# A change to a kernel

A Trainium2 kernel in raw Bass. Each change is traced through the code before it is run; then its result is given, and at the end why.

## The inputs

From the reference program:

~~~python
kernel_name = 'mk_flamingo_gated_d1_seqx_r4_e96f7a'
~~~

The reference program's inputs, by name, type and shape:

~~~text
x: float32 [16, 256, 256]
ctx_1024: float32 [16, 256, 256]
mask_BxSxS2_if1: int32 [16, 256, 256]
g_xattn: float32 [1]
g_ffn: float32 [1]
L0_xattn_Wq: float32 [256, 256]
L0_xattn_bq: float32 [256]
L0_xattn_Wk: float32 [256, 256]
L0_xattn_bk: float32 [256]
L0_xattn_Wv: float32 [256, 256]
L0_xattn_bv: float32 [256]
L0_xattn_Wo: float32 [256, 256]
L0_xattn_bo: float32 [256]
L0_ffn_rhs: float32 [256, 256]
~~~

## The kernel

This version passes the check below. Parts that the changes do not touch are left out, as marked.

~~~python
import numpy as np
import concourse.bass as bass
from concourse import mybir
from contextlib import ExitStack
F32 = mybir.dt.float32
F32R = mybir.dt.float32r
BF16 = mybir.dt.bfloat16
I32 = mybir.dt.int32
ACT = mybir.ActivationFunctionType
ALU = mybir.AluOpType
AXX = mybir.AxisListType.X
B, S, D, H = 16, 256, 256, 16
R = D // H
P = 128
T = S // P
DH = D // P
RING = 3
STACK = 4 * R
ZERO_TO = 96
# ... lines 20 to 26 stand in the diff
QMAX = 127.0
AMIN = 1e-12
MAGIC = 1.5 * 2.0 ** 23
NEG = -(2.0 ** 60)
SCALE = 1.0 / float(np.sqrt(R))
def build(nc, x, ctx, mask, g_x, g_f, wq, bq, wk, bk, wv, bv, wo, bo, rhs, out, den_scratch):
    with ExitStack() as stack:
        def sb(name, shape, dt=F32):
            return stack.enter_context(nc.sbuf_tensor(name, shape, dt))
# ... lines 36 to 39 left out
        ident = sb("ident", [P, P])
        neg_ident = sb("neg_ident", [P, T, T, P], BF16)
        ones = sb("ones", [P, P])
        neg_magic = sb("neg_magic", [P, 1])
# ... lines 44 to 48 left out
        q_bias = sb("q_bias", [P, 2])
# ... lines 50 to 55 left out
        gates = sb("gates", [P, 2])
        gate_row = sb("gate_row", [1, 2])
        x_in = sb("x_in", [P, T, D])
        ctx_in = sb("ctx_in", [P, T, D])
# ... lines 60 to 68 left out
        ct = sb("ct", [P, DH, S])
        q_hi = sb("q_hi", [P, 2, S], F32R)
        q_lo = sb("q_lo", [P, 2, S], F32R)
        k_hi = sb("k_hi", [P, 2, S], F32R)
        k_lo = sb("k_lo", [P, 2, S], F32R)
        qs = [sb(f"q_stack{i}", [P, H, S], F32R) for i in range(RING)]
        ks = [sb(f"k_stack{i}", [P, H, S], F32R) for i in range(RING)]
        va = [sb(f"v_ones{i}", [P, T, H, R + 1]) for i in range(RING)]
        zeros = [sb(f"mask_zero{i}", [P, T, S], BF16) for i in range(RING)]
        any_zero = sb("any_zero", [P, RING])
        flag = sb("flag", [1, 1])
        flag_each = sb("flag_each", [1, RING])
        neg_max = sb("neg_max", [P, T, H])
        max_row = sb("max_row", [H, S], F32R)
        probs = sb("probs", [P, PROBS, T, S])
        attn_strips = sb("attn_strips", [P, H // G, S])
        x_all = sb("x_all", [P, B, T, D])
        attn_t = sb("attn_t", [P, 2, S])
        den = sb("den", [64, 64])
        den_inv = sb("den_inv", [64, 64])
        den_all = sb("den_all", [P, 2, S])
        x2 = sb("x2", [P, T, D])
        stats2 = sb("stats2", [P, T, 6])
        moments2 = sb("moments2", [P, T, 2])
        var_eps2 = sb("var_eps2", [P, T])
        neg_mean2 = sb("neg_mean2", [P, T])
# ... lines 95 to 97 left out
        amax = sb("amax", [P, T])
        row_scale = sb("row_scale", [P, T])
        row_inv = sb("row_inv", [P, T])
        y_q = sb("y_q", [P, DH, S], BF16)
        res = sb("res", [P, T, D])
        s1 = [pb(f"s1_{i}", [P, T, S]) for i in range(S1_BANKS)]
        s2 = [pb(f"s2_{i}", [P, T, S]) for i in range(2)]
        pv = pb("pv", [P, 2, S])
        work_a = pb("work_a", [P, 2, S])
        work_c = pb("work_c", [P, 2, S])
# ... lines 108 to 111 left out
        WQ, WK, WV, WO, WR, WOP, RT = range(7)
# ... lines 113 to 122 left out
        sm = {n: sem(n) for n in names}
        q_stacked = [sem(f"q_stacked{i}") for i in range(RING)]
# ... lines 125 to 129 left out
        def count(b, per, plus=0):
            k, c = b
            return k * (RING * per) + (c * per + plus)
        def bank(b, h):
            return (b[1] * H + h) % S1_BANKS
        def late(b, n):
            return (b[0], b[1] + n)
        def ring(b):
            return b[1] % RING
        def turn(b, per):
            return b[0] * per + (b[1] // RING + 1) * per
        def index(b):
            return b[0] * RING + b[1]
        def first(b):
            return isinstance(b[0], int) and b[0] * RING + b[1] == 0
# ... lines 145 to 157 left out
        def plain(engine):
            engine.wait_ge(sm["weights_loaded"], 80)
        def held(engine, value):
            return value if isinstance(value, int) else engine.snap(value)
        def live(b):
            return not is_static(b) or 0 <= index(b) < B
        block = stack.enter_context(nc.Block())
        @block.sync
        def _(sp):
# ... lines 167 to 172 left out
            def dram(a, b):
                return a[bass.ds(index(b), 1)].rearrange("a (t p) d -> p (a t) d", p=P)
            def load_x(b):
                plain(sp)
                if not first(b):
                    sp.wait_ge(sm["xb_ready"], count(b, 1))
                sp.dma_start(x_in[:], dram(x, b)).then_inc(sm["x_loaded"], 16)
            def load_ctx(b):
                plain(sp)
                if not first(b):
                    sp.wait_ge(sm["ctx_transposed"], count(b, 1))
                sp.dma_start(ctx_in[:], dram(ctx, b)).then_inc(sm["ctx_loaded"], 16)
            def load_mask(b):
                plain(sp)
                if not first(b):
                    sp.wait_ge(sm["mask_flagged"], count(b, 1))
                sp.dma_start(mask_in[:], dram(mask, b)).then_inc(sm["mask_loaded"], 16)
            def stack_parts(dst, order, hi, lo, done):
                for n, part in enumerate(order):
                    sp.dma_start(dst[n * R:(n + 1) * R, :, :].bitcast(F32), (lo if part else hi)[:].bitcast(F32)).then_inc(done, 16)
            def step(i):
                e, a, c, f = late(i, 3), late(i, 2), late(i, -1), late(i, -2)
                if live(a):
# ... lines 196 to 219 stand in the diff
                    sp.dma_start(den_scratch[:, :, :].rearrange("j g s -> (j g s)").rearrange("(p q) -> p q", q=64),
                                 den_inv[:]).then_inc(sm["den_stored"], 16)
                    sp.wait_ge(sm["den_stored"], count(c, 16, 16))
                    for j in range(G):
# ... lines 224 to 235 stand in the diff
                    sp.dma_start(part[STACK:ZERO_TO].bitcast(F32),
                                 res[0:ZERO_TO - STACK, 0:1].to_broadcast([ZERO_TO - STACK, H, S])).then_inc(sm["stacks_filled"], 16)
                sp.dma_start(ks[i][SHIFT_ROW:KROWS].bitcast(F32),
                             res[0:1, 1:2].to_broadcast([1, H, S])).then_inc(sm["stacks_filled"], 16)
            load_x((0, 0))
            load_ctx((0, 0))
            load_mask((0, 0))
            run(sp, step)
            sp.wait_ge(sm["out_stored"], 16 * B)
        @block.gpsimd
        def _(pool):
            pool.memset(ones[:], 1.0).then_inc(sm["pool_prep"], 1)
            pool.memset(ident[:], 0.0).then_inc(sm["pool_prep"], 1)
            pool.memset(neg_half[:], -0.5).then_inc(sm["pool_prep"], 1)
            pool.memset(neg_magic[:], -MAGIC).then_inc(sm["pool_prep"], 1)
            pool.memset(any_zero[:], 0.0).then_inc(sm["pool_prep"], 1)
            pool.memset(neg_ident[:], 0.0).then_inc(sm["pool_prep"], 1)
            pool.wait_ge(sm["pool_prep"], 6)
            pool.affine_select(out=ident[:], in_=ident[:], compare_op=ALU.not_equal, fill=1.0, base=0,
                               pattern=[[-1, P]], channel_multiplier=1).then_inc(sm["pool_prep"], 1)
            pool.wait_ge(sm["pool_prep"], 7)
            for t in range(T):
                pool.tensor_scalar(neg_ident[:, t, t], ident[:], NEG, 0.0, ALU.mult, ALU.add).then_inc(sm["const_ready"], 1)
            for i in range(RING):
                pool.memset(va[i][:, :, :, R:R + 1], 1.0).then_inc(sm["const_ready"], 1)
            def step(i):
                e, c, f = late(i, 3), late(i, -1), late(i, -2)
                if live(f):
                    if not first(f):
                        pool.wait_ge(sm["y_transposed"], count(f, 1))
                    pool.wait_ge(sm["ln2_ready"], count(f, 2, 2))
                    pool.tensor_tensor(rstd2[:], var_eps2[:], neg_half[:], ALU.pow).then_inc(sm["rstd2_done"], 1)
                    one = held(pool, count(f, 1, 1))
                    pool.wait_ge(sm["rstd2_done"], one)
                    pool.tensor_tensor(shift2[:], neg_mean2[:], rstd2[:], ALU.mult).then_inc(sm["shift2_done"], 1)
                    plain(pool)
                    pool.wait_ge(sm["shift2_done"], one)
# ... lines 273 to 278 stand in the diff
                    pool.wait_ge(sm["ln_ready"], count(e, 2, 2))
                    pool.tensor_tensor(rstd[:], var_eps[:], neg_half[:], ALU.pow).then_inc(sm["rstd_done"], 1)
                    one = held(pool, count(e, 1, 1))
                    pool.wait_ge(sm["rstd_done"], one)
                    pool.tensor_tensor(shift[:], neg_mean[:], rstd[:], ALU.mult).then_inc(sm["shift_done"], 1)
                    plain(pool)
                    pool.wait_ge(sm["shift_done"], one)
                    for t in range(T):
                        pool.tensor_scalar(xn[:, t], x_in[:, t], rstd[:, t:t + 1], shift[:, t:t + 1],
                                           ALU.mult, ALU.add).then_inc(sm["xn_ready"], 1)
                    if first(e):
                        pool.wait_ge(sm["dve_prep"], DVE_PREP_ALL)
                    for t in range(T):
                        ins = pool.tensor_tensor(x_all[:, bass.ds(index(e), 1), t, :], x_in[:, t:t + 1],
                                                 out_bias[:].rearrange("p (a d) -> p a d", a=1), ALU.add)
                    ins.then_inc(sm["xb_ready"], 1)
# ... lines 295 to 304 stand in the diff
            def evacuate_heads(dst, src):
                for d in range(DH):
                    for hf in range(2):
                        act.activation(dst[:, d, hf].rearrange("p (r h) -> p r h", h=H // 2),
                                       src[:, d].rearrange("p (h f r) -> p f r h", f=2, r=R)[:, hf],
                                       ACT.Copy).then_inc(sm["act_prep"], 1)
            act.wait_ge(sm["pe_prep"], 1)
            evacuate_heads(wq_t, s2[0])
            evacuate_heads(wk_t, s2[1])
            act.activation(wv_t[:], s1[0][:], ACT.Copy).then_inc(sm["act_prep"], 1)
            act.activation(wo_t[:], s1[1][:], ACT.Copy).then_inc(sm["act_prep"], 1)
            act.activation(q_bias[:], work_c[:, 0, 0:2], ACT.Copy).then_inc(sm["act_prep"], 1)
            act.activation(k_bias[:], work_c[:, 0, 2:4], ACT.Copy).then_inc(sm["act_prep"], 1)
            act.activation(v_bias[:], work_c[:, 0, 4:6], ACT.Copy).then_inc(sm["act_prep"], 1)
            act.activation(gates[:], work_c[:, 0, 6:8], ACT.Tanh).then_inc(sm["act_prep"], 1)
            act.wait_ge(sm["pe_prep"], 2)
            act.wait_ge(sm["pool_prep"], 6)
            act.activation(rhs_q[:], work_a[:], ACT.Identity, bias=neg_magic[:, 0:1]).then_inc(sm["act_prep"], 1)
            def step(i):
                e, a, m, b, c, f = late(i, 3), late(i, 2), late(i, 1), i, late(i, -1), late(i, -2)
                def exp_head(h):
                    act.wait_ge(sm["s2_done"], count(b, H, h + 1))
                    if h % G == 0 and (h >= PROBS or not first(b)):
                        act.wait_ge(sm["pv_done"], count(b, 4, (h - PROBS) // G + 1))
                    act.activation(probs[:, h % PROBS], s2[h % 2][:], ACT.Exp, scale=SCALE).then_inc(sm["probs_ready"], 1)
                def strips(b, g):
# ... lines 331 to 337 stand in the diff
                    if not first(a):
                        act.wait_ge(stacked[ring(late(a, -1))], turn(late(a, -1), 64))
# ... lines 340 to 383 stand in the diff
                        act.activation(max_row[:], work_a[0:H, 0, :], ACT.Copy).then_inc(sm["max_row_ready"], 1)
                        act.wait_ge(sm["max_row_ready"], count(m, 1, 1))
                        act.dma_start(qs[ring(m)][SHIFT_ROW:KROWS, :, :].bitcast(F32),
# ... lines 387 to 392 stand in the diff
            dve.memset(res[:, 0], 0.0).then_inc(sm["dve_prep"], 1)
            dve.memset(res[:, 1], 1.0).then_inc(sm["dve_prep"], 1)
            dve.memset(pv[:], 0.0).then_inc(sm["dve_prep"], 1)
            dve.wait_ge(sm["weights_loaded"], 80)
            dve.wait_ge(sm["rows_loaded"], 96)
            for t in range(T):
                for j in range(G):
                    dve.tensor_copy(
                        w_in[:, WOP, t, 64 * j:64 * j + 64].rearrange("p (r g) -> p r g", g=G),
                        w_in[:, WO, t].rearrange("p (g j r) -> p j r g", g=G, j=G)[:, j]).then_inc(sm["dve_prep"], 1)
            for n in range(2):
                for hf in range(2):
                    dve.tensor_copy(ordered[n][:, hf * P:(hf + 1) * P].rearrange("p (r h) -> p r h", r=R),
                                    rows[n].rearrange("p (h f r) -> p f r h", f=2, r=R)[:, hf]).then_inc(sm["dve_prep"], 1)
            for j in range(G):
                dve.tensor_copy(ordered[2][:, 64 * j:64 * j + 64].rearrange("p (r g) -> p r g", g=G),
                                rows[2].rearrange("p (g j r) -> p j r g", g=G, j=G)[:, j]).then_inc(sm["dve_prep"], 1)
            dve.wait_ge(sm["pe_prep"], 1)
            dve.tensor_reduce(rhs_amax[:, 0], s1[2][:], AXX, ALU.max, apply_absolute_value=True).then_inc(sm["dve_prep"], 1)
            dve.wait_ge(sm["dve_prep"], DVE_PREP_PERM + 1)
            dve.tensor_scalar(rhs_amax[:, 1], rhs_amax[:, 0], AMIN, 1.0 / QMAX, ALU.max, ALU.mult).then_inc(sm["dve_prep"], 1)
            dve.wait_ge(sm["dve_prep"], DVE_PREP_PERM + 2)
            dve.reciprocal(rhs_amax[:, 2], rhs_amax[:, 1]).then_inc(sm["dve_prep"], 1)
            dve.wait_ge(sm["dve_prep"], DVE_PREP_PERM + 3)
            for t in range(2):
                dve.tensor_scalar(w_in[:, RT, t], s1[2][:, t], rhs_amax[:, 2, t:t + 1], MAGIC,
                                  ALU.mult, ALU.add).then_inc(sm["dve_prep"], 1)
            dve.wait_ge(sm["pool_prep"], 7)
            dve.wait_ge(sm["act_prep"], ACT_PREP_GATES)
            for t in range(2):
                dve.tensor_scalar(w_in[:, WQ, t, 0:P], ident[:], rhs_amax[:, 1, t:t + 1], None,
                                  ALU.mult).then_inc(sm["dve_prep"], 1)
                dve.tensor_scalar(w_in[:, WK, t, 0:P], ones[:], v_bias[:, t:t + 1], None,
                                  ALU.mult).then_inc(sm["dve_prep"], 1)
            dve.wait_ge(sm["pe_prep"], 3)
            dve.tensor_scalar(rhs_scale[:], work_c[:, 0], gates[:, 1:2], None, ALU.mult).then_inc(sm["dve_prep"], 1)
            dve.tensor_scalar(out_bias[:], work_c[:, 1], gates[:, 0:1], None, ALU.mult).then_inc(sm["dve_prep"], 1)
            def step(i):
                e, a, m, b, c, f = late(i, 3), late(i, 2), late(i, 1), i, late(i, -1), late(i, -2)
                def reduce_scores(b, h):
                    if h == 0 and not first(b):
                        dve.wait_ge(sm["max_transposed"], count(b, 1))
                    dve.wait_ge(sm["s1_done"], count(b, H, h + 1))
                    dve.tensor_reduce(neg_max[:, :, h:h + 1], s1[bank(b, h)][:], AXX, ALU.max,
                                      negate=True).then_inc(sm["s1_reduced"], 1)
                def low_part(dst, hi, bias, hi_ready, ready):
                    dve.wait_ge(hi_ready, count(a, 2, 2))
                    for hf in range(2):
                        dve.scalar_tensor_tensor(dst[:, hf], work_a[:, hf], bias[:, hf:hf + 1],
                                                 hi[:, hf].bitcast(F32), ALU.add, ALU.subtract).then_inc(ready, 1)
                for n in range(H):
                    if n + LEAD < H and live(m):
                        reduce_scores(m, n + LEAD)
                    if n + LEAD >= H and live(a):
# ... lines 447 to 453 stand in the diff
                        if not first(a):
# ... lines 455 to 493 stand in the diff
                        else:
                            dve.wait_ge(sm["stacks_filled"], 16 * 3 * RING)
# ... lines 496 to 523 stand in the diff
            pe.wait_ge(sm["const_ready"], T + RING)
            pe.wait_ge(sm["dve_prep"], DVE_PREP_PERM)
            for n, dst in ((WQ, s2[0]), (WK, s2[1]), (WV, s1[0]), (WOP, s1[1]), (WR, s1[2])):
                for t in range(2):
                    for d in range(2):
                        pe.transpose(dst[:, d, t * P:(t + 1) * P], w_in[:, n, t, d * P:(d + 1) * P], ident[:])
            for hf in range(2):
                for col, n in ((0, 0), (2, 1)):
                    pe.matmul(work_c[:, 0, col + hf:col + hf + 1],
                              ordered[n][:, hf * P:(hf + 1) * P], ones[0:1, 0:1], start=True, stop=True)
                pe.matmul(work_c[:, 0, 4 + hf:5 + hf], ordered[2][:, hf * P:(hf + 1) * P], ones[0:1, 0:1],
                          start=True, stop=True)
            pe.matmul(work_c[:, 0, 6:8], ones[0:1, :], gate_row[0:1, :], start=True, stop=True).then_inc(sm["pe_prep"], 1)
            pe.wait_ge(sm["dve_prep"], DVE_PREP_PERM + 5)
            for t in range(2):
                for d in range(2):
                    last = pe.transpose(work_a[:, d, t * P:(t + 1) * P], w_in[:, RT, t, d * P:(d + 1) * P], ident[:])
            last.then_inc(sm["pe_prep"], 1)
            pe.wait_ge(sm["dve_prep"], DVE_PREP_PERM + 9)
            pe.wait_ge(sm["act_prep"], ACT_PREP_GATES)
            for t in range(2):
                pe.matmul(work_c[:, 0, t * P:(t + 1) * P], ones[:], w_in[:, WQ, t, 0:P], start=True, stop=True)
# ... lines 546 to 551 left out
            def step(i):
                e, a, m, b, c, f = late(i, 3), late(i, 2), late(i, 1), i, late(i, -1), late(i, -2)
                def scores_by_key(h, masked):
# ... lines 555 to 559 left out
                    for kt in range(T):
                        last = pe.matmul(s2[h % 2][:, kt], k[0:KROWS, h, kt * P:(kt + 1) * P],
                                         q[0:KROWS, h, :], start=True, stop=not masked)
                        if masked:
                            for qt in range(T):
                                last = pe.matmul(s2[h % 2][:, kt], z[:, qt, kt * P:(kt + 1) * P],
                                                 neg_ident[:, qt], start=False, stop=(qt == T - 1))
                    last.then_inc(sm["s2_done"], 1)
                def scores_by_query(b, h, masked):
# ... lines 569 to 574 left out
                    for qt in range(T):
                        last = pe.matmul(s1[bank(b, h)][:, qt], q[0:ZERO_TO, h, qt * P:(qt + 1) * P],
                                         k[0:ZERO_TO, h, :], start=True, stop=not masked)
                        if masked:
                            last = pe.matmul(s1[bank(b, h)][:, qt], neg_ident[:, 0, 0], z[:, qt],
                                             start=False, stop=True)
                    last.then_inc(sm["s1_done"], 1)
                def values(b, g):
                    pe.wait_ge(sm["probs_ready"], count(b, H, G * g + G))
                    if g == 0:
                        pe.wait_ge(sm["v_ready"], count(b, 1, 1))
                    if g > 0 or not first(b):
                        pe.wait_ge(sm["strips_ready"], count(b, 4, g))
                    for kt in range(T):
                        for j in range(G):
                            last = pe.matmul(pv[32 * j:32 * j + R + 1, 0], va[ring(b)][:, kt, G * g + j],
                                             probs[:, (G * g + j) % PROBS, kt], start=(kt == 0), stop=(kt == T - 1))
                    last.then_inc(sm["pv_done"], 1)
                def transpose(dst, src, done):
                    for t in range(T):
                        for d in range(DH):
                            last = pe.transpose(dst[:, d, t * P:(t + 1) * P], src[:, t, d * P:(d + 1) * P], ident[:])
                    last.then_inc(done, 1)
                def project(dst, n, left, right):
                    for d in range(DH):
                        last = pe.matmul(dst[:, n], left(d), right(d), start=(d == 0), stop=(d == DH - 1))
                    return last
                def project_q(n):
                    if n == 0:
                        pe.wait_ge(sm["k_lo_ready"], count(a, 2, 2))
# ... lines 605 to 633 stand in the diff
                        pe.wait_ge(sm["max_row_ready"], count(m, 1))
                    for t in range(T):
                        last = pe.transpose(work_a[0:H, 0, t * P:(t + 1) * P], neg_max[:, t], ident[:])
                    last.then_inc(sm["max_transposed"], 1)
                def ffn():
                    pe.wait_ge(sm["yq_ready"], count(f, 1, 1))
                    for t in range(T):
                        for d in range(DH):
                            last = pe.matmul(work_c[:, t], y_q[:, d, t * P:(t + 1) * P], rhs_q[:, d],
                                             start=(d == 0), stop=(d == DH - 1))
                    last.then_inc(sm["ffn_done"], 1)
                def slots(n0, n1, masked):
                    for n in range(n0, n1):
                        if live(b):
                            scores_by_key(n, masked)
                        if n + LEAD < H and live(m):
# ... lines 650 to 694 stand in the diff
                            project_k(1).then_inc(sm["k_projected"], 1)
                def part(n0, n1, flagged):
                    if flagged:
                        has_zero = pe.value_load(flag[0:1, 0:1].bitcast(I32))
                        with pe.If(has_zero != 0):
                            slots(n0, n1, True)
                        with pe.Else():
                            slots(n0, n1, False)
                    else:
                        slots(n0, n1, False)
                part(0, H - LEAD, live(b) or live(m))
                part(H - LEAD, H, live(a) or live(b))
# ... lines 707 to 723 left out
~~~

## The check

Each version is built for the chip and then run in the instruction-level simulator with its race detector on. The run must end, and the outputs must be finite and agree with the reference within bounds. A version can fail by a data race, a semaphore race, a deadlock, NaN or inf, wrong values, a read of memory that it has not written, or a refusal by the build. The simulator fills memory that was never written with NaN and refuses most reads of bytes that still belong to an earlier tile. The race detector takes semaphore waits and drains, with what follows from them, as order. Queue order serves between TensorE's matmuls and transposes, except in the row-tile case below; on another engine it does not order a compute instruction's write after an earlier compute instruction's read, whatever the distance. It also counts as data races, when nothing orders them, two engines on one PSUM bank and 32-partition quadrant, reads included; two matmuls from different row tiles of one tiling mode into one bank and quadrant; and two Pool instructions in which different Q7 cores both read or both write the same 16 partitions, the cores being counted from each operand's start partition. A wait on an engine's compute instruction covers its earlier compute instructions. Most reads of SBUF or PSUM bytes last written under another tensor's name are refused, padding included.

## Change 1, to the kernel above

~~~diff
--- before.py
+++ after.py
@@ -20,7 +20,7 @@
 SHIFT_ROW = ZERO_TO
 KROWS = SHIFT_ROW + 1
 G = 4
-LEAD = 5
+LEAD = 4
 PROBS = 8
 S1_BANKS = 3
 EPS = 1e-5
@@ -196,24 +196,14 @@
                     plain(sp)
                     sp.wait_ge(sm["k_lo_ready"], count(a, 2, 2))
                     stack_parts(ks[ring(a)], (0, 1, 0, 1), k_hi, k_lo, k_stacked[ring(a)])
-                if live(a) and live(late(a, 1)):
-                    load_mask(late(a, 1))
                 if live(c):
                     plain(sp)
                     sp.wait_ge(sm["strips_ready"], count(c, 4, 4))
-                    for j in range(G):
-                        sp.dma_start(den[16 * j:16 * j + 16, :],
-                                     attn_strips[32 * j + R:32 * j + R + 1, :, :]).then_inc(sm["den_loaded"], 16)
+                    sp.dma_start(den[:], attn_strips[R:P:32, :, :]).then_inc(sm["den_loaded"], 16)
                     for j in range(G):
                         at = 64 * (j % 2)
                         sp.dma_start(attn_t[at:at + 64, j // 2, :],
                                      attn_strips[32 * j:32 * j + R, :, :]).then_inc(sm["attn_loaded"], 16)
-                if live(late(e, 1)):
-                    load_x(late(e, 1))
-                if live(a):
-                    plain(sp)
-                    sp.wait_ge(sm["q_lo_ready"], count(a, 2, 2))
-                    stack_parts(qs[ring(a)], (0, 0, 1, 1), q_hi, q_lo, q_stacked[ring(a)])
                 if live(c):
                     plain(sp)
                     sp.wait_ge(sm["den_inverted"], count(c, 1, 1))
@@ -224,12 +214,20 @@
                         at = 64 * (j % 2)
                         sp.dma_start(den_all[at:at + 64, j // 2, :],
                                      den_scratch[j].partition_broadcast(R)).then_inc(sm["den_spread"], 16)
+                if live(a) and live(late(a, 1)):
+                    load_mask(late(a, 1))
+                if live(a):
+                    plain(sp)
+                    sp.wait_ge(sm["q_lo_ready"], count(a, 2, 2))
+                    stack_parts(qs[ring(a)], (0, 0, 1, 1), q_hi, q_lo, q_stacked[ring(a)])
+                if live(late(e, 1)):
+                    load_ctx(late(e, 1))
+                if live(late(e, 1)):
+                    load_x(late(e, 1))
                 if live(f):
                     plain(sp)
                     sp.wait_ge(sm["res_ready"], count(f, 1, 1))
                     sp.dma_start(dram(out, f), res[:]).then_inc(sm["out_stored"], 16)
-                if live(late(e, 1)):
-                    load_ctx(late(e, 1))
             sp.wait_ge(sm["dve_prep"], 2)
             for i in range(RING):
                 for part in (ks[i], qs[i]):
@@ -273,6 +271,10 @@
                     for t in range(T):
                         pool.tensor_scalar(y[:, t], x2[:, t], rstd2[:, t:t + 1], shift2[:, t:t + 1],
                                            ALU.mult, ALU.add).then_inc(sm["y_ready"], 1)
+                if live(c):
+                    pool.wait_ge(sm["attn_loaded"], count(c, 64, 64))
+                    pool.wait_ge(sm["den_spread"], count(c, 64, 64))
+                    pool.tensor_tensor(attn_t[:], attn_t[:], den_all[:], ALU.mult).then_inc(sm["attn_ready"], 1)
                 if live(e):
                     if not first(e):
                         pool.wait_ge(sm["x_transposed"], count(e, 1))
@@ -295,10 +297,6 @@
                 if live(f):
                     pool.wait_ge(sm["ffn_scaled"], count(f, 2, 2))
                     pool.tensor_tensor(res[:], res[:], x2[:], ALU.add).then_inc(sm["res_ready"], 1)
-                if live(c):
-                    pool.wait_ge(sm["attn_loaded"], count(c, 64, 64))
-                    pool.wait_ge(sm["den_spread"], count(c, 64, 64))
-                    pool.tensor_tensor(attn_t[:], attn_t[:], den_all[:], ALU.mult).then_inc(sm["attn_ready"], 1)
             run(pool, step)
         @block.scalar
         def _(act):
@@ -331,7 +329,7 @@
                     act.wait_ge(sm["pv_done"], count(b, 4, g + 1))
                     if g == 0 and not first(b):
                         act.wait_ge(sm["attn_loaded"], count(b, 64))
-                        act.wait_ge(sm["den_loaded"], count(b, 64))
+                        act.wait_ge(sm["den_loaded"], count(b, 16))
                     act.activation(attn_strips[:, g], pv[:, 0], ACT.Copy).then_inc(sm["strips_ready"], 1)
                 def round_heads(dst, bias, projected, ready, stacked):
                     act.wait_ge(projected, count(a, 1, 1))
@@ -340,44 +338,42 @@
                     for hf in range(2):
                         act.activation(dst[:, hf], work_a[:, hf], ACT.Identity, bias=bias[:, hf:hf + 1]).then_inc(ready, 1)
                 for n in range(H):
-                    if live(b):
-                        exp_head(n)
                     if n == 0 and live(a):
                         round_heads(k_hi, k_bias, sm["k_projected"], sm["k_hi_ready"], k_stacked)
                     if n == 2 and live(c):
                         strips(c, 3)
                     if n == 4 and live(a):
                         round_heads(q_hi, q_bias, sm["q_projected"], sm["q_hi_ready"], q_stacked)
-                    if n == 6 and live(a):
-                        act.wait_ge(sm["flag_counted"], count(a, 1, 1))
-                        act.activation(flag_each[:], work_a[0:1, 1, 0:RING], ACT.Copy,
-                                       accum_out=flag[:]).then_inc(sm["flag_ready"], 1)
-                    if n == 6 and live(f):
-                        act.wait_ge(sm["y_transposed"], count(f, 1, 1))
-                        if not first(f):
-                            act.wait_ge(sm["ffn_done"], count(f, 1))
-                        act.activation(y_q[:], work_c[:], ACT.Identity, bias=neg_magic[:, 0:1]).then_inc(sm["yq_ready"], 1)
                     if n == 6 and live(b):
                         strips(b, 0)
+                    if n == 7 and live(a):
+                        act.wait_ge(sm["flag_counted"], count(a, 1, 1))
+                        act.activation(flag_each[:], work_c[0:1, 1, 0:RING], ACT.Copy,
+                                       accum_out=flag[:]).then_inc(sm["flag_ready"], 1)
                     if n == 8 and live(a):
                         act.wait_ge(sm["v_projected"], count(a, 1, 1))
                         if not below(a, RING):
                             act.wait_ge(sm["pv_done"], count(late(a, -RING), 4, 4))
                         act.activation(va[ring(a)][:, :, :, 0:R], work_a[:].rearrange("p t (h r) -> p t h r", r=R),
                                        ACT.Copy).then_inc(sm["v_ready"], 1)
-                    if n == 10 and live(e):
+                    if n == 9 and live(f):
+                        act.wait_ge(sm["y_transposed"], count(f, 1, 1))
+                        if not first(f):
+                            act.wait_ge(sm["ffn_done"], count(f, 1))
+                        act.activation(y_q[:], work_c[:], ACT.Identity, bias=neg_magic[:, 0:1]).then_inc(sm["yq_ready"], 1)
+                    if n == 10 and live(b):
+                        strips(b, 1)
+                    if n == 11 and live(e):
+                        act.wait_ge(sm["ctx_transposed"], count(e, 1, 1))
+                        if not first(e):
+                            act.wait_ge(sm["v_projected"], count(e, 1))
+                        act.activation(ct[:], work_a[:], ACT.Copy).then_inc(sm["ct_ready"], 1)
+                    if n == 13 and live(e):
                         act.wait_ge(sm["x_transposed"], count(e, 1, 1))
                         if not first(e):
                             act.wait_ge(sm["q_projected"], count(e, 1))
                         act.activation(xt[:], work_a[:], ACT.Copy).then_inc(sm["xt_ready"], 1)
-                    if n == 10 and live(b):
-                        strips(b, 1)
-                    if n == 12 and live(e):
-                        act.wait_ge(sm["ctx_transposed"], count(e, 1, 1))
-                        if not first(e):
-                            act.wait_ge(sm["v_projected"], count(e, 1))
-                        act.activation(ct[:], work_a[:], ACT.Copy).then_inc(sm["ct_ready"], 1)
-                    if n == 13 and live(m):
+                    if n == 14 and live(m):
                         act.wait_ge(sm["max_transposed"], count(m, 1, 1))
                         if not first(m):
                             act.wait_ge(sm["shift_stacked"], count(m, 16))
@@ -387,6 +383,8 @@
                                       max_row[:].bitcast(F32)).then_inc(sm["shift_stacked"], 16)
                     if n == 14 and live(b):
                         strips(b, 2)
+                    if live(b):
+                        exp_head(n)
             run(act, step)
         @block.vector
         def _(dve):
@@ -447,7 +445,35 @@
                         reduce_scores(a, n + LEAD - H)
                     if n == 0 and live(a):
                         low_part(k_lo, k_hi, k_bias, sm["k_hi_ready"], sm["k_lo_ready"])
-                    if n == 1 and live(a):
+                    if n == 1 and live(f):
+                        dve.wait_ge(sm["o_projected"], count(f, 1, 1))
+                        if not first(f):
+                            dve.wait_ge(sm["res_ready"], count(f, 1))
+                            dve.wait_ge(sm["y_ready"], count(f, 2))
+                        dve.wait_ge(sm["xb_ready"], count(f, 1, 1))
+                        dve.scalar_tensor_tensor(x2[:].rearrange("p t d -> p (t d)"),
+                                                 work_c[:].rearrange("p t d -> p (t d)"), gates[:, 0:1],
+                                                 x_all[:, bass.ds(index(f), 1)].rearrange("p a t d -> p (a t d)"),
+                                                 ALU.mult, ALU.add).then_inc(sm["x2_ready"], 1)
+                    if n == 2 and live(f):
+                        dve.wait_ge(sm["x2_ready"], count(f, 1, 1))
+                        for t in range(T):
+                            dve.bn_stats(stats2[:, t], x2[:, t]).then_inc(sm["stats2_done"], 1)
+                        dve.wait_ge(sm["stats2_done"], count(f, 2, 2))
+                    if n == 3 and live(f):
+                        for t in range(T):
+                            dve.bn_aggr(moments2[:, t], stats2[:, t]).then_inc(sm["moments2_done"], 1)
+                        dve.wait_ge(sm["moments2_done"], count(f, 2, 2))
+                        if not first(f):
+                            dve.wait_ge(sm["shift2_done"], count(f, 1))
+                        dve.tensor_scalar(var_eps2[:], moments2[:, :, 1], EPS, None, ALU.add).then_inc(sm["ln2_ready"], 1)
+                        dve.tensor_scalar(neg_mean2[:], moments2[:, :, 0], -1.0, None, ALU.mult).then_inc(sm["ln2_ready"], 1)
+                    if n == 4 and live(c):
+                        dve.wait_ge(sm["den_loaded"], count(c, 16, 16))
+                        if not first(c):
+                            dve.wait_ge(sm["den_stored"], count(c, 16))
+                        dve.reciprocal(den_inv[:], den[:]).then_inc(sm["den_inverted"], 1)
+                    if n == 4 and live(a):
                         dve.wait_ge(sm["mask_loaded"], count(a, 16, 16))
                         if not below(a, RING):
                             dve.wait_ge(sm["s2_done"], count(late(a, -RING), H, H))
@@ -455,39 +481,34 @@
                             dve.wait_ge(sm["flag_counted"], count(a, 1))
                         dve.tensor_scalar(zeros[ring(a)][:], mask_in[:], 0.0, 0.0, ALU.is_equal, ALU.max,
                                           accum_out=any_zero[:, ring(a):ring(a) + 1]).then_inc(sm["mask_flagged"], 1)
-                    if n == 2 and live(e):
+                    if n == 5 and live(a):
+                        low_part(q_lo, q_hi, q_bias, sm["q_hi_ready"], sm["q_lo_ready"])
+                    if n == 6 and live(f):
+                        dve.wait_ge(sm["y_ready"], count(f, 2, 2))
+                        dve.tensor_reduce(amax[:], y[:], AXX, ALU.max, apply_absolute_value=True).then_inc(sm["amax_done"], 1)
+                        dve.wait_ge(sm["amax_done"], count(f, 1, 1))
+                        dve.tensor_scalar(row_scale[:], amax[:], AMIN, 1.0 / QMAX, ALU.max, ALU.mult).then_inc(sm["scale_done"], 1)
+                        dve.wait_ge(sm["scale_done"], count(f, 1, 1))
+                        dve.reciprocal(row_inv[:], row_scale[:]).then_inc(sm["inv_done"], 1)
+                    if n == 7 and live(f):
+                        dve.wait_ge(sm["inv_done"], count(f, 1, 1))
+                        for t in range(T):
+                            dve.tensor_scalar(y[:, t], y[:, t], row_inv[:, t:t + 1], MAGIC,
+                                              ALU.mult, ALU.add).then_inc(sm["rounded"], 1)
+                    if n == 8 and live(e):
                         dve.wait_ge(sm["x_loaded"], count(e, 16, 16))
                         if not first(e):
                             dve.wait_ge(sm["shift_done"], count(e, 1))
                         for t in range(T):
                             dve.bn_stats(stats[:, t], x_in[:, t]).then_inc(sm["stats_done"], 1)
                         dve.wait_ge(sm["stats_done"], count(e, 2, 2))
-                    if n == 3 and live(e):
+                    if n == 9 and live(e):
                         for t in range(T):
                             dve.bn_aggr(moments[:, t], stats[:, t]).then_inc(sm["moments_done"], 1)
                         dve.wait_ge(sm["moments_done"], count(e, 2, 2))
                         dve.tensor_scalar(var_eps[:], moments[:, :, 1], EPS, None, ALU.add).then_inc(sm["ln_ready"], 1)
                         dve.tensor_scalar(neg_mean[:], moments[:, :, 0], -1.0, None, ALU.mult).then_inc(sm["ln_ready"], 1)
-                    if n == 3 and live(f):
-                        dve.wait_ge(sm["y_ready"], count(f, 2, 2))
-                        dve.tensor_reduce(amax[:], y[:], AXX, ALU.max, apply_absolute_value=True).then_inc(sm["amax_done"], 1)
-                        dve.wait_ge(sm["amax_done"], count(f, 1, 1))
-                        dve.tensor_scalar(row_scale[:], amax[:], AMIN, 1.0 / QMAX, ALU.max, ALU.mult).then_inc(sm["scale_done"], 1)
-                        dve.wait_ge(sm["scale_done"], count(f, 1, 1))
-                        dve.reciprocal(row_inv[:], row_scale[:]).then_inc(sm["inv_done"], 1)
-                    if n == 4 and live(f):
-                        dve.wait_ge(sm["inv_done"], count(f, 1, 1))
-                        for t in range(T):
-                            dve.tensor_scalar(y[:, t], y[:, t], row_inv[:, t:t + 1], MAGIC,
-                                              ALU.mult, ALU.add).then_inc(sm["rounded"], 1)
-                    if n == 5 and live(a):
-                        low_part(q_lo, q_hi, q_bias, sm["q_hi_ready"], sm["q_lo_ready"])
-                    if n == 6 and live(c):
-                        dve.wait_ge(sm["den_loaded"], count(c, 64, 64))
-                        if not first(c):
-                            dve.wait_ge(sm["den_stored"], count(c, 16))
-                        dve.reciprocal(den_inv[:], den[:]).then_inc(sm["den_inverted"], 1)
-                    if n == 9 and live(f):
+                    if n == 12 and live(f):
                         dve.wait_ge(sm["ffn_done"], count(f, 1, 1))
                         if not first(f):
                             dve.wait_ge(sm["out_stored"], count(f, 16))
@@ -496,28 +517,6 @@
                         for t in range(T):
                             dve.scalar_tensor_tensor(res[:, t], work_c[:, t], row_scale[:, t:t + 1], rhs_scale[:],
                                                      ALU.mult, ALU.mult).then_inc(sm["ffn_scaled"], 1)
-                    if n == 14 and live(c):
-                        dve.wait_ge(sm["o_projected"], count(c, 1, 1))
-                        if not first(c):
-                            dve.wait_ge(sm["res_ready"], count(c, 1))
-                            dve.wait_ge(sm["y_ready"], count(c, 2))
-                        dve.wait_ge(sm["xb_ready"], count(c, 1, 1))
-                        dve.scalar_tensor_tensor(x2[:].rearrange("p t d -> p (t d)"),
-                                                 work_c[:].rearrange("p t d -> p (t d)"), gates[:, 0:1],
-                                                 x_all[:, bass.ds(index(c), 1)].rearrange("p a t d -> p (a t d)"),
-                                                 ALU.mult, ALU.add).then_inc(sm["x2_ready"], 1)
-                        dve.wait_ge(sm["x2_ready"], count(c, 1, 1))
-                        for t in range(T):
-                            dve.bn_stats(stats2[:, t], x2[:, t]).then_inc(sm["stats2_done"], 1)
-                        dve.wait_ge(sm["stats2_done"], count(c, 2, 2))
-                    if n == 15 and live(c):
-                        for t in range(T):
-                            dve.bn_aggr(moments2[:, t], stats2[:, t]).then_inc(sm["moments2_done"], 1)
-                        dve.wait_ge(sm["moments2_done"], count(c, 2, 2))
-                        if not first(c):
-                            dve.wait_ge(sm["shift2_done"], count(c, 1))
-                        dve.tensor_scalar(var_eps2[:], moments2[:, :, 1], EPS, None, ALU.add).then_inc(sm["ln2_ready"], 1)
-                        dve.tensor_scalar(neg_mean2[:], moments2[:, :, 0], -1.0, None, ALU.mult).then_inc(sm["ln2_ready"], 1)
             run(dve, step)
         @block.tensor
         def _(pe):
@@ -605,29 +604,35 @@
                     return project(work_a, n, lambda d: wq_t[:, d, n], lambda d: xt[:, d])
                 def project_k(n):
                     if n == 0:
-                        pe.wait_ge(sm["ct_ready"], count(e, 1, 1))
                         if live(m):
                             pe.wait_ge(sm["max_row_ready"], count(m, 1, 1))
+                        else:
+                            pe.wait_ge(sm["xt_ready"], count(e, 1, 1))
                     return project(work_a, n, lambda d: wk_t[:, d, n], lambda d: ct[:, d])
                 def project_v(n):
                     if n == 0:
-                        pe.wait_ge(sm["flag_ready"], count(a, 1, 1))
+                        pe.wait_ge(sm["q_lo_ready"], count(a, 2, 2))
                     return project(work_a, n, lambda d: ct[:, d, n * P:(n + 1) * P], lambda d: wv_t[:, d])
-                def project_out(n):
+                def project_out(b, n):
                     if n == 0:
                         pe.wait_ge(sm["attn_ready"], count(c, 1, 1))
                         if live(f):
                             pe.wait_ge(sm["ffn_scaled"], count(f, 2, 2))
+                        else:
+                            pe.wait_ge(sm["flag_ready"], count(a, 1, 1))
                     return project(work_c, n, lambda d: attn_t[:, d, n * P:(n + 1) * P], lambda d: wo_t[:, d])
                 def count_zeros():
-                    pe.wait_ge(sm["q_lo_ready"], count(a, 2, 2))
+                    if live(f):
+                        pe.wait_ge(sm["x2_ready"], count(f, 1, 1))
+                    elif not first(a):
+                        pe.wait_ge(sm["flag_ready"], count(a, 1))
                     pe.wait_ge(sm["mask_flagged"], count(a, 1, 1))
-                    pe.matmul(work_a[0:1, 1, 0:RING], ones[:, 0:1], any_zero[:], start=True, stop=True)\
+                    pe.matmul(work_c[0:1, 1, 0:RING], ones[:, 0:1], any_zero[:], start=True, stop=True)\
                         .then_inc(sm["flag_counted"], 1)
                 def transpose_max():
                     pe.wait_ge(sm["s1_reduced"], count(m, H, H))
                     if live(e):
-                        pe.wait_ge(sm["ct_ready"], count(e, 1, 1))
+                        pe.wait_ge(sm["xt_ready"], count(e, 1, 1))
                     elif live(a):
                         pe.wait_ge(sm["v_ready"], count(a, 1, 1))
                     else:
@@ -650,45 +655,47 @@
                             scores_by_query(m, n + LEAD, masked)
                         if n + LEAD >= H and live(a):
                             scores_by_query(a, n + LEAD - H, masked)
+                        if n == 0 and live(f):
+                            project_out(f, 1).then_inc(sm["o_projected"], 1)
                         if n == 1 and live(c):
                             values(c, 3)
                         if n == 2 and live(a):
                             project_q(0)
                         if n == 3 and live(a):
                             project_q(1).then_inc(sm["q_projected"], 1)
-                        if n == 5 and live(f):
-                            pe.wait_ge(sm["rounded"], count(f, 2, 2))
-                            pe.wait_ge(sm["x2_ready"], count(f, 1, 1))
-                            transpose(work_c, y, sm["y_transposed"])
-                        if n == 5 and live(a):
-                            count_zeros()
                         if n == 5 and live(b):
                             values(b, 0)
                         if n == 6 and live(a):
+                            count_zeros()
                             project_v(0)
                         if n == 7 and live(a):
                             project_v(1).then_inc(sm["v_projected"], 1)
                         if n == 8 and live(f):
-                            ffn()
-                        if n == 9 and live(e):
-                            pe.wait_ge(sm["xn_ready"], count(e, 2, 2))
+                            pe.wait_ge(sm["rounded"], count(f, 2, 2))
+                            if live(a):
+                                pe.wait_ge(sm["flag_ready"], count(a, 1, 1))
+                            else:
+                                pe.wait_ge(sm["x2_ready"], count(f, 1, 1))
+                            transpose(work_c, y, sm["y_transposed"])
+                        if n == 9 and live(b):
+                            values(b, 1)
+                        if n == 10 and live(e):
+                            pe.wait_ge(sm["ctx_loaded"], count(e, 16, 16))
                             if live(a):
                                 pe.wait_ge(sm["v_ready"], count(a, 1, 1))
+                            transpose(work_a, ctx_in, sm["ctx_transposed"])
+                        if n == 11 and live(f):
+                            ffn()
+                        if n == 12 and live(e):
+                            pe.wait_ge(sm["xn_ready"], count(e, 2, 2))
+                            pe.wait_ge(sm["ct_ready"], count(e, 1, 1))
                             transpose(work_a, xn, sm["x_transposed"])
-                        if n == 9 and live(b):
-                            values(b, 1)
-                        if n == 11 and live(e):
-                            pe.wait_ge(sm["ctx_loaded"], count(e, 16, 16))
-                            pe.wait_ge(sm["xt_ready"], count(e, 1, 1))
-                            transpose(work_a, ctx_in, sm["ctx_transposed"])
                         if n == 12 and live(c):
-                            project_out(0)
-                        if n == 12 and live(m):
-                            transpose_max()
-                        if n == 13 and live(c):
-                            project_out(1).then_inc(sm["o_projected"], 1)
+                            project_out(c, 0)
                         if n == 13 and live(b):
                             values(b, 2)
+                        if n == 13 and live(m):
+                            transpose_max()
                         if n == 14 and live(e):
                             project_k(0)
                         if n == 15 and live(e):
~~~

### Trace

1. Hunks in order, without judgement.
 - `LEAD` goes from 5 to 4. This moves the split between `reduce_scores(m, …)` and `reduce_scores(a, …)`, the matching `scores_by_query` calls, and the `part` boundary from 11 to 12.
 - sync: four `den` DMAs become one from `attn_strips[R:P:32, :, :]`; the den chain for c moves ahead of `load_mask` and the q stacks; `load_ctx`, `load_x` and the out store change order.
 - Pool: the `attn_t` multiply moves ahead of the e work.
 - ACT: `den_loaded` is counted by 16; `exp_head(n)` moves to the end of each trip; flag goes to 7 (reading `work_c`), `y_q` to 9, `ct` to 11, `xt` to 13, max to 14.
 - DVE: x2 and its statistics move to the next step (f) at 1 to 3; den and mask go to 4, y amax to 6, rounding to 7, x statistics to 8 and 9, ffn scaling from 9 to 12.
 - PE: `project_out` is split between 12 (half 0, for c) and 0 of the next step (half 1, as f); `count_zeros` moves to `work_c`; y transpose goes to 8, ctx to 10, ffn to 11, x to 12, `transpose_max` to 13.

2. The `den` DMA. Does the strided slice carry the same elements? R=16, P=128 gives partitions 16, 48, 80, 112, each with 4·256 = 1024 floats, 4096 in all; `den` is 64·64 = 4096. Flat order j·1024+g·256+s puts j on rows 16j to 16j+15, as the four DMAs did. The stride is in dim 0, so it does not offend the Trainium skill's rule (page DMA: Bandwidth & Descriptors) about partition steps in later dims. One DMA gives 16, and both waits read 16: `count(b, 16)` and `count(c, 16, 16)`. Consistent.

3. `attn_t` across the split. Half 1 for image c is now read at PE n=0 of the next step. Can sync overwrite `attn_t` first? Sync waits `strips_ready` at `count(c, 4, 4)`. That comes from ACT `strips(c, 3)`, which waits `pv_done` from `values(c, 3)` at PE n=1, after `project_out(f, 1)`. A wait on a compute instruction covers the earlier compute instructions of its engine, so the read is ordered. The same chain covers `den_scratch` and `den_all`, whose readers precede `attn_ready`.

4. `work_c` as one bank (2·256·4 = 2048 bytes). Half 1 starts with start=True, which by the Trainium skill (PSUM) clears bits over the bank and not data, so half 0 keeps its finished sum. The order is: count at PE 6 (waits `x2_ready` of f), flag at ACT 7, y transpose at PE 8 (waits `flag_ready`), `y_q` at ACT 9, ffn at PE 11 (waits `yq_ready`), scaling on DVE 12, then `project_out(c, 0)`, which waits `ffn_scaled`. Each bank access has a wait behind the last one, so no conflict is seen.

5. `work_a` order: k, q (waits `k_lo_ready`), v (waits `q_lo_ready`), ctx (waits `v_ready`), x (waits `ct_ready`), max (waits `xt_ready`), k (waits `max_row_ready`). Ordered throughout.

6. The engines' waits against each other near n=12. Take i=2: f=0, c=1, b=2, m=3, a=4, e=5, all live.
 PE n=12 issues, in order, key scores of head 12, `scores_by_query(a, 0, …)`, the x transpose, then `project_out(c, 0)`. The last waits
 `pe.wait_ge(sm["ffn_scaled"], count(f, 2, 2))`, value 2.
 PE n=13 comes afterwards: `values(b, 2)` and `transpose_max()`, which increments `max_transposed` for m=3, bringing it to 4.
 The suspicion: can DVE produce `ffn_scaled` = 2 before PE gets to n=13?

7. DVE n=12. Above the numbered blocks stands the reduction: 12+4 = 16 ≥ 16 and `live(a)`, so `reduce_scores(a, 0)` is called first. It has h == 0 and image 4 is not first, so it executes
 `dve.wait_ge(sm["max_transposed"], count(b, 1))` with b bound to a=4: value 4. Only transposes of images 0 to 3 can meet it, and image 3 is transposed at PE n=13 of this very step.
 The block `if n == 12 and live(f):`, which increments `ffn_scaled`, stands after that call in the same trip.
 So DVE at the head of n=12 waits for PE n=13, and PE at n=12 waits for DVE's later half of n=12. Each queue is walked in program order, and a wait holds what follows it.

8. Is there an escape? `ffn_scaled` is incremented only in that block, twice per image; for image 0 nothing has raised it before i=2. `max_transposed` is raised once per image. `transpose_max` sits under `if n == 13 and live(m)`, strictly behind PE n=12. The value load at the start of the second part is on PE and does not reorder. No line releases either side. In the earlier code scaling was at DVE 9, ahead of the reduction of a's head 0 at n=11, so the wait was met there.

9. Do earlier steps stop sooner? For i=1, f is −1 and not live, so `project_out` takes the `flag_ready` branch: `count(a, 1, 1)`, from ACT 7 after PE 6. DVE n=12 then waits on PE 13 without PE depending on DVE 12. For i=0 and below, c is dead. ACT's moved `exp_head` at the trip's end depends on PE of at most the same or an earlier trip: head 8 needs `pv_done` of group 0 from PE 5, which needs `exp_head(3)`. These steps run through.

10. Remaining places. Sync's den chain for c waits `den_inverted` from DVE 4, ahead of the mask load for a+1 that serves the next step; the mask for a was loaded one step before. `load_x(late(e, 1))` after `load_ctx` waits `ctx_transposed` of e from PE 10 and `xb_ready`, both ahead of n=12. Pool's attn multiply waits only on sync's DMAs; its following e work feeds PE 12. No second cycle appears. The slot waits inside the score functions are left out and are not needed for the finding.

11. Weighing: steps 6 to 8 give a cycle on every schedule, at the first step with f live (i=2). No race, unwritten read or illegal operand was found before it. The forecast is a hang: PE waiting for `ffn_scaled`, DVE for `max_transposed`.

Verdict before the run: it deadlocks (chance of passing: 4 in 100).

### Result

The version deadlocked.

~~~text
DeadlockException: Deadlock detected!
simulate(): machine quiescent with 23 timeline(s) still parked — deadlock:
  Core 0: DVE waits for PE, PE waits for DVE.
  The program has branches, so an instruction said to be still to come may never run.
  Core 0: DVE is stuck at I-2100 (EventSemaphore, just before kernel.py:434): max_transposed (Sem139) is 3 and must be >= 4. PE I-4553 (Matmult, kernel.py:641) would add 1, but comes 17 instructions after I-4532, where PE is stuck; 12 more instructions would add to it.
  Core 0: PE is stuck at I-4532 (Matmult, kernel.py:599): ff
~~~

## Trying a fix

Steps 6 to 8 found it: DVE at line 434 needs `max_transposed` 4 but sees 3, image 3's transpose lying behind PE's stop in `project_out`. The cut message likely names `ffn_scaled` there. Moving the scaling to n=11 puts it before DVE's wait.

~~~diff
--- before.py
+++ after.py
@@ -509,5 +509,5 @@
                         dve.tensor_scalar(var_eps[:], moments[:, :, 1], EPS, None, ALU.add).then_inc(sm["ln_ready"], 1)
                         dve.tensor_scalar(neg_mean[:], moments[:, :, 0], -1.0, None, ALU.mult).then_inc(sm["ln_ready"], 1)
-                    if n == 12 and live(f):
+                    if n == 11 and live(f):
                         dve.wait_ge(sm["ffn_done"], count(f, 1, 1))
                         if not first(f):
~~~

At n=11 DVE reduces head 15 of m, then scales after PE's `ffn` of the same trip, which needs only `yq_ready` from ACT 9. PE 12 can then pass `ffn_scaled` and reach `transpose_max`, releasing DVE 12. The guarding waits and the counts stay as they are. The remaining risk is a race or wrong value in the later steps that the hang hid, but the bank orders and buffer reuse recount cleanly. Chance of passing: 88 in 100.

The patched version passed the check.

The pass confirms that scaling at DVE trip 11 ends the mutual wait and that no later fault showed in the check; the patched version was not run on a chip. It cures the fault with no added wait. It gives up only the change's trip-12 place for the scaling. Issuing `project_out(c, 0)` after `transpose_max()` in PE trip 13 is another place the code shows, not run.

## Why change 1 failed

The rule is that each engine issues its queue in program order, so a wait may not stand ahead of the very work that its own release depends on through another engine. It comes from the code's issue order. In the passing kernel the same waits stood, but the scaling at DVE trip 9 preceded the `max_transposed` wait at trip 11.

A chip would hang too: the Trainium skill's page on hangs names unsatisfiable semaphore waits as a cause.

The trace in hindsight. Steps 6 to 8 decided it, and they hold: the message confirms both parked engines, and its values fit i=2 only, since m=i+1. The result settles step 9's doubt whether an earlier step stops sooner: three maxima were transposed. Steps 9 and 10 rested partly on score functions whose waits are left out. The orderings found in steps 3 to 5 fit the patched version's pass. Its one line moves the scaling of step 4 to trip 11, still between `ffn` and `project_out(c, 0)`.

To carry over. When a block that signals another engine is moved to a later trip of a hand-ordered schedule, list the waits that now stand ahead of it on its own queue, and check whether any is met only by work behind the wait that the moved signal releases. Run this at the first step in which every stage involved is live.
